# A change to a kernel

A Trainium2 kernel in Tile. Each change is traced through the code before it is run; then its result is given, and at the end why.

## The inputs

From the reference program:

~~~python
kernel_name = 'mk_flamingo_gated_d2_seqx_r4_36c070'
~~~

The reference program's inputs, by name, type and shape:

~~~text
x: float32 [8, 256, 512]
ctx_2048: float32 [8, 256, 512]
g_xattn: float32 [2]
g_ffn: float32 [2]
L0_ffn_w_gate_up: float32 [4096, 512]
L0_ffn_w_proj: float32 [512, 2048]
L1_xattn_q_w: float32 [512, 512]
L1_xattn_q_b: float32 [512]
L1_xattn_k_w: float32 [512, 512]
L1_xattn_k_b: float32 [512]
L1_xattn_v_w: float32 [512, 512]
L1_xattn_v_b: float32 [512]
L1_xattn_k_img_w: float32 [512, 512]
L1_xattn_k_img_b: float32 [512]
L1_xattn_v_img_w: float32 [512, 512]
L1_xattn_v_img_b: float32 [512]
L1_xattn_o_w: float32 [512, 512]
L1_xattn_o_b: float32 [512]
L1_xattn_norm_q_w: float32 [512]
L1_xattn_norm_k_w: float32 [512]
L1_xattn_norm_k_img_w: float32 [512]
L1_ffn_w_norm: float32 [512]
L1_ffn_w_gv: float32 [4096, 512]
L1_ffn_w_out: float32 [512, 2048]
~~~

## The kernel

This version passes the check below. Parts that the changes do not touch are left out, as marked.

~~~python
import math
from contextlib import ExitStack
import concourse.bass as bass
import concourse.tile as tile
from concourse import mybir
from concourse.masks import make_identity
from concourse._compat import with_exitstack
F32 = mybir.dt.float32
F16 = mybir.dt.float16
BF = mybir.dt.bfloat16
F8 = mybir.dt.float8e4
U8 = mybir.dt.uint8
AF = mybir.ActivationFunctionType
ALU = mybir.AluOpType
AX = mybir.AxisListType
PSUM = bass.MemoryType.PSUM
DRAM = bass.MemoryType.DRAM
P = 128
B, S, D = 8, 256, 512
NT = B * S // P
NH, HD = 16, 32
DC = D // P
HID = 4 * D
HC = HID // P
GROUP = 64
LN_EPS = 1e-5
MAGIC = 12582912.0
MIN_SCALE = 172 * 2.0**-34
QW = 1024
UP0 = 2.0**10
H0 = 2.0**-21
GATE0 = UP0 * D * 129 / 128
TOP = 60000.0
NEVER = -1e30
MP = 3
LAG = 3
AHEAD0 = 1
YB = 4
SR = 8
@with_exitstack
def flamingo_kernel(
    ctx: ExitStack,
    tc: tile.TileContext,
    x: bass.AP,
    cx: bass.AP,
    cxT: bass.AP,
    g_xattn: bass.AP,
    g_ffn: bass.AP,
    guT: bass.AP,
    projT: bass.AP,
    q_wT: bass.AP,
    k_wT: bass.AP,
    v_wT: bass.AP,
    o_wT: bass.AP,
    q_b: bass.AP,
    k_b: bass.AP,
    v_b: bass.AP,
    o_b: bass.AP,
    nq_w: bass.AP,
    nk_w: bass.AP,
    n_w: bass.AP,
# ... lines 62 to 64 left out
):
    nc = tc.nc
    xf = x.rearrange("b s d -> (b s) d")
    of = out.rearrange("b s d -> (b s) d")
    const = ctx.enter_context(tc.tile_pool(name="const", bufs=1))
    small = ctx.enter_context(tc.tile_pool(name="small", bufs=4))
    att = ctx.enter_context(tc.tile_pool(name="att", bufs=2))
    dram = ctx.enter_context(tc.tile_pool(name="dram", bufs=1, space=DRAM))
    ps = ctx.enter_context(tc.tile_pool(name="ps", bufs=1, space=PSUM))
    part_ps = {}
    def bank(tag, shape=(P, 512), dtype=F32, name=None):
        pool, n = part_ps[tag]
        return pool.tile(list(shape), dtype, tag=tag, name=name or tag, bufs=n)
    def banks(stack, name, **tags):
        pool = stack.enter_context(
            tc.tile_pool(name=name, bufs=1, space=PSUM, reuse_waits="tile")
        )
        part_ps.clear()
        part_ps.update({tag: (pool, n) for tag, n in tags.items()})
    def pair(shape, dtype=F32, name="s"):
        return ps.tile(list(shape), dtype, tag="s", name=name, bufs=2)
    xs = {}
    stage = {}
    def reach(i, n):
        assert stage.get(i, 0) == n - 1, (i, n)
        stage[i] = n
    def want(i, n):
        assert stage.get(i, 0) == n, (i, n)
    def load_x(i, pool):
        xs[i] = pool.tile([P, D], F32, tag=f"x{i}", name=f"x{i}", bufs=1)
        nc.sync.dma_start(out=xs[i], in_=xf[i * P : (i + 1) * P, :])
    gates = const.tile([P, 4], F32, name="gates")
    nc.scalar.dma_start(out=gates[:, 0:2], in_=g_xattn.partition_broadcast(P))
    nc.scalar.dma_start(out=gates[:, 2:4], in_=g_ffn.partition_broadcast(P))
    tg = const.tile([P, 4], F32, name="tg")
    nc.scalar.activation(tg, gates, AF.Tanh)
    hid = const.tile([P, 3], F32, name="hid")
    ident = const.tile([P, P], F32, name="ident")
    make_identity(nc, ident)
    ident_b = const.tile([P, P], BF, name="ident_b")
    make_identity(nc, ident_b)
    ones = const.tile([P, HD], F32, name="ones")
    nc.gpsimd.memset(ones, 1.0)
    row1 = const.tile([1, P], F32, name="row1")
    nc.gpsimd.memset(row1, 1.0)
    junk = const.tile([P, D], BF, name="junk")
    mhalf = const.tile([P, 4], F32, name="mhalf")
    nc.gpsimd.memset(mhalf, -0.5)
    blk = const.tile([P, P], BF, name="blk")
# ... lines 114 to 116 left out
    chosen = const.tile([P, DC], F32, name="chosen")
    nc.vector.tensor_reduce(
        chosen,
        ident.rearrange("p (r k g) -> p g r k", r=4, g=DC)[:, :, :, 0:MP],
        AX.XY,
        ALU.add,
    )
    sel = const.tile([P, DC, P], BF, name="sel")
    for g in range(DC):
        nc.vector.tensor_copy(sel[:, g, :], chosen[:, g : g + 1].broadcast_to([P, P]))
    pick = const.tile([P, DC, HD], F32, name="pick")
    nc.gpsimd.memset(pick, 0.0)
    for g in range(DC):
        nc.gpsimd.memset(pick[:, g, SR * g : SR * (g + 1)], 1.0)
    own = const.tile([P, HD], F32, name="own")
    nc.vector.tensor_reduce(own, ident.rearrange("p (r c) -> p c r", r=4), AX.X, ALU.add)
    def masks(name, sign, free):
        t = const.tile([P, 4, HD], F32, tag="mask_t", name="mask_t")
        nc.gpsimd.memset(t, NEVER)
        for base, step, mult in ((0, -HD, 1), (HD - 1, HD, -1)):
            nc.gpsimd.affine_select(
                out=t, in_=t, compare_op=ALU.is_ge, fill=0.0, base=base,
                pattern=[[step, 4], [0, HD]], channel_multiplier=mult,
            )
        nc.gpsimd.affine_select(
            out=t, in_=t, compare_op=ALU.is_ge, fill=0.0, base=-1,
            pattern=[[sign * HD, 4], [sign, HD]], channel_multiplier=-sign,
        )
        moving = const.tile([P, HD], F32, tag="mask_m", name="mask_m")
        nc.vector.tensor_reduce(moving, t.rearrange("p r c -> p c r"), AX.X, ALU.add)
        rest = const.tile([P, 1], F32, tag="mask_r", name="mask_r")
        nc.vector.tensor_scalar_mul(rest, own[:, free : free + 1], NEVER)
        out = const.tile([P, HD], BF, name=f"{name}_m")
        nc.vector.tensor_scalar_add(out, moving, rest)
        fixed = const.tile([P, 4, P], BF, name=f"{name}_f")
        nc.gpsimd.memset(fixed, 0.0)
        kept = slice(0, free) if free else slice(1, HD)
        for i in range(4):
            nc.vector.tensor_copy(fixed[:, i, HD * i + kept.start : HD * i + kept.stop], own[:, kept])
            far = slice(0, HD * i) if free else slice(HD * (i + 1), P)
            n = far.stop - far.start
            if n:
                nc.vector.tensor_copy(fixed[:, i, far], own[:, free : free + 1].broadcast_to([P, n]))
        return fixed, out
    mask_q = masks("mask_q", 1, HD - 1)
    mask_k = masks("mask_k", -1, 0)
    mz = []
    for k in range(2):
        mz.append(const.tile([P, 2, P], BF, name=f"mz{k}"))
        nc.gpsimd.memset(mz[k], 0.0)
    class Tensor:
        held = False
        last = None
        def kept(self, ins):
            if self.held:
                self.last = behind(ins, self.last)
            return ins
        def matmul(self, *args, **kwargs):
            return self.kept(nc.tensor.matmul(*args, **kwargs))
        def transpose(self, *args, **kwargs):
            return self.kept(nc.tensor.transpose(*args, **kwargs))
    pe = Tensor()
    exp = [None]
    def rsqrt(src, n, mult, add):
        t = small.tile([P, 4], F32, tag="rs_t", name="rs_t")
        nc.vector.tensor_scalar(t[:, :n], src, mult, add, ALU.mult, ALU.add)
        r = small.tile([P, 4], F32, tag="rs_r", name="rs_r")
        nc.gpsimd.tensor_tensor(r[:, :n], t[:, :n], mhalf[:, :n], ALU.pow)
        return r
    def moments(tiles):
        mv = small.tile([P, 2, 2], F32, tag="ln_mv", name="ln_mv")
        for i, t in enumerate(tiles):
            st = small.tile([P, 6], F32, tag="ln_st", name="ln_st")
            nc.vector.bn_stats(st, t)
            nc.vector.bn_aggr(mv[:, i, :], st)
        return mv
    def layernorm(tiles, pool, tag, square=1.0):
        n = len(tiles)
        mv = moments(tiles)
        nc.vector.tensor_scalar_mul(mv[:, :n, 0], mv[:, :n, 0], -1.0)
        r = rsqrt(mv[:, :n, 1], n, square, square * LN_EPS)
        ys = []
        for i, t in enumerate(tiles):
            y = pool.tile([P, D], F32, tag=tag, name=tag, bufs=YB)
            nc.gpsimd.tensor_scalar(y, t, mv[:, i, 0:1], r[:, i : i + 1], ALU.add, ALU.mult)
            ys.append(y)
        return ys
    def elementwise(engine, dst, a, b, op):
        (nc.vector if engine == "V" else nc.gpsimd).tensor_tensor(dst, a, b, op)
    def behind(ins, last):
        if last is not None:
            tc.add_manual_dep(
                ins.ins,
                last.ins.name,
                mybir.DependencyInfo(mybir.DependencyClass.NoSync, mybir.DependencyReason.DATA),
                reason="behind",
            )
        return ins
    class Row:
        last = None
        def matmul(self, *args, **kwargs):
            self.last = behind(pe.matmul(*args, **kwargs), self.last)
    def diagonal(s):
        return s.rearrange("p (b k) -> p b k", b=2)[:, :, 0:P]
    def masked(row, s, fixed, moving):
        for i in range(4):
            for r in HEADS:
                rows = slice(HD * r, HD * (r + 1))
                row.matmul(
                    diagonal(s[r // 2][:, r % 2, :])[:, :, HD * i : HD * (i + 1)],
                    lhsT=fixed[rows, i, :],
                    rhs=moving[rows].unsqueeze(1).broadcast_to([HD, 2, HD]),
                    start=(i == 0),
                    stop=False,
                    skip_group_check=True,
                )
    HEADS = (2, 3, 0, 1)
    def turned(srcs, dst):
        t = pair((P, 2, DC, P), name="turned")
        for i, src in enumerate(srcs):
            for c in range(DC):
                pe.transpose(t[:, i, c, :], src[:, c * P : (c + 1) * P], ident)
        nc.scalar.copy(dst.rearrange("p c (i t) -> p i c t", i=2), t)
    def linear(dst, srcT, i, w):
        for c in range(DC):
            pe.matmul(
                dst,
                lhsT=srcT[:, c, i * P : (i + 1) * P],
                rhs=w(c),
                start=(c == 0),
                stop=(c == DC - 1),
            )
    class Attention:
        n = 0
        def __init__(self, b):
            self.b = b
            self.done_steps = 0
            self.mz = mz[Attention.n % 2]
            Attention.n += 1
        def counted(self, first, steps):
            def run(f, n):
                assert self.done_steps == n, ("order", n)
                f()
                self.done_steps += 1
            return [lambda f=f, n=n: run(f, n) for n, f in enumerate(steps, first)]
        def new(self, tag, shape, dtype=F32, bufs=2):
            return att.tile([P, *shape], dtype, tag=tag, name=tag, bufs=bufs)
        def scores(self, g):
            if g == 0:
                self.nm = small.tile([P, 4, 2, DC], F32, tag="nm", name="nm", bufs=2)
            qT, kT = self.qT, self.kT
            s = [pair((P, 2, 512)) for _ in range(2)]
            at = (0, P if self.causal else S)
            to = (P if self.causal else S, S)
            row = Row()
            if self.causal:
                masked(row, s, *mask_q)
            for qb in range(2):
                for r in HEADS:
                    rows = slice(HD * r, HD * (r + 1))
                    row.matmul(
                        s[r // 2][:, r % 2, at[qb] : at[qb] + to[qb]],
                        lhsT=qT[rows, g, qb * P : (qb + 1) * P],
                        rhs=kT[rows, g, 0 : to[qb]],
                        start=not self.causal,
                        stop=True,
                        skip_group_check=self.causal,
                    )
            for j in (1, 0):
                nm = self.nm[:, 2 * j : 2 * j + 2, :, g]
                if self.causal:
                    for qb in range(2):
                        nc.vector.tensor_reduce(
                            nm[:, :, qb],
                            s[j][:, :, at[qb] : at[qb] + to[qb]],
                            AX.X,
                            ALU.max,
                            negate=True,
                        )
                else:
                    nc.vector.tensor_reduce(
                        nm, s[j].rearrange("p r (q k) -> p r q k", q=2), AX.X, ALU.max, negate=True
                    )
        def parts(self):
            part = self.mz.rearrange("p q (r k g) -> p k r q g", r=4, g=DC)
            rest = small.tile([P, 4, 2, DC], F32, tag="nmr", name="nmr", bufs=2)
            src = self.nm
            for k in range(MP):
                for q in range(2):
                    if k + 1 < MP:
# ... lines 307 to 311 left out
                        )
                    else:
                        nc.gpsimd.tensor_scalar(
                            part[:, k, :, q], src[:, :, q], 1.0, 0.0, ALU.mult, ALU.add
                        )
                src = rest
        def shift(self):
            t = pair((P, 2, P), BF, name="nt")
            for q in range(2):
                pe.transpose(t[:, q, :], self.mz[:, q, :], ident_b)
            self.nT = self.new("nT", [S], BF)
            nc.vector.tensor_copy(self.nT, t.rearrange("p q t -> p (q t)"))
        def exps(self, g):
            qT, kT, nT = self.qT, self.kT, self.nT
            s = [pair((P, 2, 512)) for _ in range(2)]
            at = (0, S)
            q0 = (0, P if self.causal else 0)
            row = Row()
            if self.causal:
                masked(row, s, *mask_k)
            for kb in range(2):
                w = S - q0[kb]
                for r in HEADS:
                    rows = slice(HD * r, HD * (r + 1))
                    row.matmul(
                        s[r // 2][:, r % 2, at[kb] : at[kb] + w],
                        lhsT=kT[rows, g, kb * P : (kb + 1) * P],
                        rhs=qT[rows, g, q0[kb] : S],
                        start=not self.causal,
                        stop=False,
                        skip_group_check=self.causal,
                    )
                for r in HEADS:
                    rows = slice(HD * r, HD * (r + 1))
                    row.matmul(
                        s[r // 2][:, r % 2, at[kb] : at[kb] + w],
                        lhsT=sel[rows, g, :],
                        rhs=nT[rows, q0[kb] : S],
                        start=False,
                        stop=True,
                        skip_group_check=self.causal,
                    )
            n = at[1] + S - q0[1]
            self.p = [self.new("p", [2, n], bufs=4) for _ in range(2)]
            for j in (1, 0):
                exp[0] = nc.scalar.activation(self.p[j], s[j][:, :, 0:n], AF.Exp)
            self.at, self.q0 = at, q0
        def weigh(self, g, p):
            at, q0 = self.at, self.q0
            o = bank("o", (P, 2, S))
            for k in range(2):
                for kb in range(2):
                    for r in range(4):
                        h = 4 * g + r
                        pe.matmul(
                            o[HD * r : HD * (r + 1), k, q0[kb] : S],
                            lhsT=pick[:, g, :] if k else self.v[:, kb, h * HD : (h + 1) * HD],
                            rhs=p[r // 2][:, r % 2, at[kb] : at[kb] + S - q0[kb]],
                            start=(kb == 0),
                            stop=(kb == 1),
                            skip_group_check=self.causal,
                        )
            if g == 0:
                self.oT = self.new("oT", [DC + 2, S], bufs=1)
                self.sums = self.oT[:, DC, :]
            behind = DC + (g > 0)
            nc.scalar.copy(self.oT[:, g : behind + 1 : behind - g], o)
            if g > 0:
                nc.gpsimd.tensor_tensor(self.sums, self.sums, self.oT[:, behind, :], ALU.add)
        def looks(self):
            return self.counted(
                self.nready,
                [*(lambda g=g: self.scores(g) for g in range(DC)), self.parts, self.shift],
            )
        def weighs(self, late=False):
            def exps(g):
                self.exps(g)
                ps[g] = self.p
            ps = {}
            steps = [lambda: exps(0)]
            for g in range(DC):
                if g + 1 < DC:
                    steps.append(lambda g=g: exps(g + 1))
                steps.append(lambda g=g: self.weigh(g, ps.pop(g)))
            if late:
                steps[5:7] = steps[6], steps[5]
            return self.counted(self.nready + DC + 2, steps)
        def finish(self, steps):
            return self.counted(self.nready + 3 * DC + 2, steps)
    class Attention0(Attention):
        causal = True
        nready = 3
        def ready(self):
            def load():
                self.kT = self.new("kT", [DC, S])
                nc.sync.dma_start(out=self.kT, in_=cxT[self.b].rearrange("(c p) s -> p c s", p=P))
                self.v = self.new("v", [2, D])
                nc.sync.dma_start(out=self.v, in_=cx[self.b].rearrange("(k p) d -> p k d", p=P))
            def norm():
                rows = [xs[2 * self.b], xs[2 * self.b + 1]]
                self.y = layernorm(rows, att, "y", float(HD))
            def turn():
                self.qT = self.new("qT", [DC, S])
                turned(self.y, self.qT)
            return self.counted(0, [load, norm, turn])
        def done(self):
            def add():
                t = pair((P, 2, D), name="back")
                sums = bank("o", (P, 2, P), name="sums")
                for i in range(2):
                    rows = slice(i * P, (i + 1) * P)
                    for c in range(DC):
                        pe.transpose(
                            t[:, i, c * P : (c + 1) * P], self.oT[:, c, rows], ident
                        )
                    pe.transpose(sums[:, i, :], self.sums[:, rows], ident)
                inv = small.tile([P, 2, DC, 4], F32, tag="inv", name="inv", bufs=2)
                nc.vector.reciprocal(
                    inv, sums.rearrange("p i (r g e) -> p i g r e", r=4, g=DC)[:, :, :, :, 0]
                )
                for i in range(2):
                    xt = xs[2 * self.b + i]
                    w = self.oT[:, 2 * i : 2 * i + 2, :].rearrange("p c t -> p (c t)")
                    nc.vector.tensor_tensor(
                        w.rearrange("p (h c) -> p h c", h=NH),
                        t[:, i, :].rearrange("p (h c) -> p h c", h=NH),
                        inv[:, i].rearrange("p g r -> p (g r)").unsqueeze(2).broadcast_to([P, NH, HD]),
                        ALU.mult,
                    )
                    nc.vector.scalar_tensor_tensor(
                        xt, w, tg[:, 0:1], xt, ALU.mult, ALU.add
                    )
                    reach(2 * self.b + i, 1)
            return self.finish([add])
    def load_w(pool, name, wT):
        w = pool.tile([P, DC, D], F32, tag=f"w{name}", name=f"w{name}", bufs=1)
        nc.sync.dma_start(out=w, in_=wT.rearrange("(c p) o -> p c o", p=P))
        return w
    def load_row(pool, name, row, tag=None, bufs=1):
        t = pool.tile([P, D], F32, tag=tag or f"r{name}", name=f"r{name}", bufs=bufs)
        nc.scalar.dma_start(out=t, in_=row.partition_broadcast(P))
        return t
    def timeline(*jobs):
        steps = []
        for j, (a, z, job) in enumerate(jobs):
            steps += [(a + (z - a) * (n + 0.5) / len(job), j, step) for n, step in enumerate(job)]
        for _, _, step in sorted(steps, key=lambda e: e[:2]):
            step()
    def at(b, *steps):
        return [(b + n / 16, b + n / 16, [step]) for n, step in steps]
    kd1 = [dram.tile([P, DC * S], F32, name=f"kd1_{b}") for b in range(B)]
    vd1 = [dram.tile([P, 2 * D], F32, name=f"vd1_{b}") for b in range(B)]
    gvq = [[dram.tile([P, HID], U8, name=f"gvq{c}{k}") for k in range(2)] for c in range(DC)]
    outq = [dram.tile([P, 4 * D], U8, name=f"outq{c}") for c in range(4)]
    x0 = ctx.enter_context(tc.tile_pool(name="x0", bufs=1))
    w0ctx = ExitStack()
    w0p = w0ctx.enter_context(tc.tile_pool(name="w0", bufs=1))
    wpr = [w0p.tile([P, 2 * D], BF, tag=f"pr{c}", name=f"pr{c}") for c in range(HC // 2)]
    wgu = [w0p.tile([P, 2 * HID], BF, tag=f"gu{c}", name=f"gu{c}") for c in range(DC)]
    f0 = w0ctx.enter_context(tc.tile_pool(name="f0", bufs=2))
# ... lines 472 to 480 left out
    NGU = 2 * HID * DC // D
    smax = w0p.tile([P, D], BF, name="smax")
    nc.gpsimd.memset(smax, 0.0)
    def scale0():
        top = small.tile([P, 2], F32, tag="top", name="top")
        nc.vector.tensor_reduce(top[:, 0:1], smax, AX.X, ALU.max)
        t = bank("mean", (P, P), name="top_t")
        pe.transpose(t[0:1, :], top[:, 0:1], ident)
        nc.vector.tensor_reduce(top[0:1, 1:2], t[0:1, :], AX.X, ALU.max)
        nc.vector.tensor_scalar(top[0:1, 1:2], top[0:1, 1:2], GATE0 * (2 / TOP) ** 0.5, None, ALU.mult)
        nc.vector.tensor_tensor(top[0:1, 1:2], top[0:1, 1:2], top[0:1, 1:2], ALU.mult)
        t = bank("mean", (P, 1), name="top_b")
        pe.matmul(t, lhsT=row1, rhs=top[0:1, 1:2], start=True, stop=True)
        nc.vector.reciprocal(hid[:, 0:1], t)
        nc.vector.tensor_scalar(hid[:, 1:2], t, H0, None, ALU.mult)
        nc.vector.tensor_tensor(hid[:, 2:3], hid[:, 1:2], tg[:, 2:3], ALU.mult)
    ws = {}
    AHEAD = 2
    def load0(u, work):
        if u < len(units0):
            ws[u] = work.tile([P, D], F32, tag="w", name="w", bufs=3)
            nc.sync.dma_start(out=ws[u], in_=units0[u][0])
    def quantize0(u, work):
        load0(u + AHEAD, work)
        w, dst = ws.pop(u), units0[u][1]
        a, sign, s, m = (
            work.tile([P, D], BF, tag=tag, name=tag, bufs=4) for tag in ("a", "sg", "s", "m")
# ... lines 508 to 510 left out
        mean = bank("mean")
        pe.matmul(mean, lhsT=blk, rhs=a, start=True, stop=True)
        nc.scalar.copy(s, mean)
        nc.vector.tensor_scalar_max(s, s, MIN_SCALE)
# ... lines 515 to 521 left out
    def normed(src, w, bias, nw, dst, pool, tag, out2):
        st = {}
        def first(i):
            if i == 0:
                st["ss"] = small.tile([P, 2], F32, tag="ss", name="ss")
                st["t"] = []
                st["out"] = out2()
            t = pool.tile([P, D], F32, tag=tag, name="lin", bufs=YB if tag == "y" else 2)
            out = st["out"](i)
            linear(out, src(), i, w)
            nc.vector.tensor_tensor(t, out, bias(), ALU.add)
            nc.scalar.activation(junk, t, AF.Square, accum_out=st["ss"][:, i : i + 1])
            st["t"].append(t)
        def scale():
            r = rsqrt(st["ss"], 2, 1.0 / D, 1e-6)
            for i, t in enumerate(st["t"]):
                if nw is None:
                    nc.gpsimd.tensor_scalar(t, t, r[:, i : i + 1], 0.0, ALU.mult, ALU.add)
                else:
                    nc.vector.scalar_tensor_tensor(t, t, r[:, i : i + 1], nw(), ALU.mult, ALU.mult)
        def turn():
            turned(st["t"], dst())
        return [lambda: first(0), lambda: first(1), scale, turn]
    def lin_banks():
        t = [bank("lin"), None]
        def get(i):
            if t[i] is None:
                t[i] = bank("lin")
            return t[i]
        return get
    def lin_out():
        if "py" in part_ps:
            return lambda i: bank("py", name="lin")
        t = pair((P, 2, D), name="lin2")
        return lambda i: t[:, i, :]
    def keys_values(b, prep):
        st = {}
        def load():
            st["cT"] = prep.tile([P, DC, S], F32, tag="cT", name="cT", bufs=2)
            nc.sync.dma_start(out=st["cT"], in_=cxT[b].rearrange("(c p) s -> p c s", p=P))
        def new_keys():
            st["k"] = prep.tile([P, DC, S], F32, tag="k1", name="k1", bufs=1)
            return st["k"]
        def store():
            nc.sync.dma_start(out=kd1[b], in_=st["k"].rearrange("p c t -> p (c t)"))
        def values(kb):
            if kb == 0:
                st["v"] = prep.tile([P, 2, D], F32, tag="v1", name="v1", bufs=1)
            pl = bank("lin")
            linear(pl, st["cT"], kb, lambda c: wv[:, c, :])
            nc.vector.tensor_tensor(st["v"][:, kb, :], pl, rvb, ALU.add)
            if kb == 1:
                nc.sync.dma_start(out=vd1[b], in_=st["v"].rearrange("p k d -> p (k d)"))
        keys = normed(
            lambda: st["cT"], lambda c: wk[c], lambda: rkb, None, new_keys, prep, "lin", lin_banks
        )
        return [load, *keys, store, lambda: values(0), lambda: values(1)]
    att0 = [Attention0(b) for b in range(B)]
    with ExitStack() as part:
        banks(part, "ps0", o=1, mean=1, lin=2)
        prep = part.enter_context(tc.tile_pool(name="prep", bufs=1, side="right"))
        kv = [step for b in range(B) for step in keys_values(b, prep)]
        wk = [prep.tile([P, D], F32, tag=f"wk{c}", name=f"wk{c}") for c in range(DC)]
# ... lines 585 to 594 left out
        load_x(3, x0)
        a, z = att0[0], att0[1]
        timeline(
            (0.0, 0.6, [lambda u=u: quantize0(u, prep) for u in range(len(units0))]),
            (0.7, 0.7, [scale0]),
            (0.0, 0.9, kv[1:]),
            (0.02, 0.1, a.ready()),
            (0.12, 0.3, a.looks()),
            (0.3, 0.6, a.weighs()),
            (0.6, 0.65, a.done()),
            (0.4, 0.5, z.ready()),
            (0.62, 0.8, z.looks()),
            (0.85, 1.0, z.weighs()),
        )
    block = {}
    class Feed0:
        def __init__(self, b):
            self.b = b
            self.hs = {}
            self.acc = [None, None]
        def ready(self):
            def norm():
                rows = [xs[2 * self.b], xs[2 * self.b + 1]]
                want(2 * self.b, 1)
                want(2 * self.b + 1, 1)
                self.y = layernorm(rows, att, "y", UP0**-2)
            def turn():
                self.xT = f0.tile([P, 2, 2 * DC, P], F16, tag="xT", name="xT", bufs=2)
                for i, y in enumerate(self.y):
                    pp = f0.tile([P, 2, D], F16, tag="yp", name="yp", bufs=1)
                    nc.scalar.copy(pp[:, 0], y)
                    nc.vector.tensor_tensor(pp[:, 1], y, pp[:, 0], ALU.subtract)
                    nc.sync.dma_start(
                        out=self.xT[:, i], in_=pp.rearrange("p h d -> p (h d)"), transpose=True
                    )
            return [norm, turn]
        def hidden(self, i, c):
            if c == 0:
                self.acc[i] = f0.tile([P, 2, P], F32, tag="acc", name="acc", bufs=2)
            gu = bank("gu", (P, 2, 2, P))
            for k in range(2):
                for half in range(2):
                    j = k * HID + (2 * c + half) * P
                    for dc in range(DC):
                        for part in range(2):
                            pe.matmul(
                                gu[:, k, half, :],
                                lhsT=wgu[dc][:, j : j + P],
                                rhs=self.xT[:, i, part * DC + dc, :],
                                start=(dc == 0 and part == 0),
                                stop=(dc == DC - 1 and part == 1),
                            )
            h = f0.tile([P, 2, P], F32, tag="h", name="h", bufs=3)
            block["A"] = nc.scalar.activation(h, gu[:, 0], AF.Tanh, scale=0.5 / UP0)
            nc.vector.scalar_tensor_tensor(h, h, 1.0, gu[:, 0], ALU.add, ALU.mult)
            nc.vector.scalar_tensor_tensor(h, h, hid[:, 0:1], gu[:, 1], ALU.mult, ALU.mult)
            hs = f0.tile([P, 2, 2, P], F16, tag="hs", name="hs", bufs=5)
            nc.scalar.copy(hs[:, 0], h)
            elementwise("VP"[c % 2], hs[:, 1], h, hs[:, 0], ALU.subtract)
            sq = self.acc[i] if c == 0 else h
            nc.scalar.activation(sq, h, AF.Square, scale=hid[:, 1:2])
            if c > 0:
                block["P"] = nc.gpsimd.tensor_tensor(self.acc[i], self.acc[i], sq, ALU.add)
            if c == HC // 2 - 1:
                acc = self.acc[i]
                nc.gpsimd.tensor_tensor(acc[:, 0], acc[:, 0], acc[:, 1], ALU.add)
            return hs
        def project(self, c, hs):
            if c == 0:
                self.ys = bank("y")
            for half in range(2):
                for part in range(2):
                    pe.matmul(
                        self.ys,
                        lhsT=hs[:, part, half, :],
                        rhs=wpr[c][:, half * D : (half + 1) * D],
                        start=(c == 0 and half == 0 and part == 0),
                        stop=(c == HC // 2 - 1 and half == 1 and part == 1),
                    )
        def step(self, n):
            if n < HC:
                self.hs[n] = self.hidden(n // 8, n % 8)
            n -= LAG
            if n >= 0:
                if n % 8 == 7 - AHEAD0:
                    self.factor(n // 8)
                self.project(n % 8, self.hs.pop(n))
                if n % 8 == 7:
                    self.add(n // 8)
        def factor(self, i):
            ssq = bank("o", (P, 1), name="ssq")
            pe.matmul(ssq, lhsT=self.acc[i][:, 0], rhs=ones[:, 0:1], start=True, stop=True)
            r = rsqrt(ssq, 1, 1.0 / HID, 2.0**-23)
            rg = small.tile([P, 1], F32, tag="rgf", name="rgf")
            nc.vector.tensor_tensor(rg, r[:, 0:1], hid[:, 2:3], ALU.mult)
            self.rg = rg
        def add(self, i):
            xt = xs[2 * self.b + i]
            nc.vector.scalar_tensor_tensor(xt, self.ys, self.rg, xt, ALU.mult, ALU.add)
            reach(2 * self.b + i, 2)
        def chunks(self):
            return [lambda n=n: self.step(n) for n in range(HC + LAG)]
    units1 = [
        (gvT[c * P : (c + 1) * P, j : j + QW], gvq[c][j // HID][:, j % HID : j % HID + QW], 0)
        for c in range(DC)
        for j in range(0, 2 * HID, QW)
    ] + [
        (
            outT[2 * c * P : 2 * (c + 1) * P, :].rearrange("(a p) d -> p a d", p=P),
# ... lines 704 to 709 left out
    l1sum = const.tile([P, n1], F32, name="l1sum")
    winv = const.tile([P, 2], F32, name="winv")
    wscale = const.tile([P, 2], F32, name="wscale")
    def load1(u):
        src = units1[u][0]
        w = q1.tile([P, QW], F32, tag="w1", name="w1", bufs=2)
        wv = w if len(src.shape) == 2 else w.rearrange("p (a d) -> p a d", d=D)
        nc.sync.dma_start(out=wv, in_=src)
        return w
    seen = [0, 0]
    left = []
    def measure1(u):
        seen[0] += 1
        w = load1(u)
        a = q1.tile([P, QW], BF, tag="q", name="a1", bufs=2)
        behind(nc.scalar.activation(a, w, AF.Abs, accum_out=l1sum[:, u : u + 1]), block["A"])
    def scales1():
        n = 2 * HID * DC // QW
        assert seen == [n1, 0]
        sums = small.tile([P, 2], F32, tag="wsum", name="wsum")
        nc.vector.tensor_reduce(sums[:, 0:1], l1sum[:, 0:n], AX.X, ALU.add)
        nc.vector.tensor_reduce(sums[:, 1:2], l1sum[:, n:], AX.X, ALU.add)
        total = bank("gu", (P, 2), name="total")
        square = q1.tile([P, P], F32, tag="q8", name="square", bufs=2)
        nc.gpsimd.memset(square, 1.0)
        pe.matmul(total, lhsT=square, rhs=sums, start=True, stop=True)
        for k, m in enumerate((2 * HID * D, HID * D)):
            nc.vector.tensor_scalar(
# ... lines 738 to 740 left out
    def quantize1(u):
        seen[1] += 1
        assert seen[0] == n1
        w = load1(u)
        _, dst, k = units1[u]
        ins = nc.gpsimd.tensor_scalar(w, w, wscale[:, k : k + 1], MAGIC, ALU.mult, ALU.add)
        behind(ins, block["P"])
        hold1()
        q = q1.tile([P, QW], BF, tag="q", name="q1", bufs=2)
        nc.gpsimd.tensor_scalar(q, w, 1.0, -MAGIC, ALU.mult, ALU.add)
        def hold():
            q8 = q1.tile([P, QW], F8, tag="q8", name="q8", bufs=2)
            nc.vector.tensor_scalar(q8, q, 1.0, -1.0, ALU.min, ALU.max, saturate=False)
            nc.sync.dma_start(out=dst, in_=q8.bitcast(U8))
        left.append(hold)
    def hold1():
        while left:
            left.pop()()
    class Attention1(Attention):
        causal = False
        nready = 7
        def ready(self):
            def norm():
                rows = [xs[2 * self.b], xs[2 * self.b + 1]]
                want(2 * self.b, 2)
                want(2 * self.b + 1, 2)
                self.y = layernorm(rows, att, "y")
            def turn():
                self.xT = x2.tile([P, DC, S], F32, tag="xT1", name="xT1", bufs=1)
                turned(self.y, self.xT)
            def load():
                self.kT = self.new("kT", [DC, S])
                nc.sync.dma_start(out=self.kT.rearrange("p c t -> p (c t)"), in_=kd1[self.b])
                self.v = self.new("v", [2, D])
                nc.sync.dma_start(out=self.v.rearrange("p k d -> p (k d)"), in_=vd1[self.b])
            def new_queries():
                self.qT = self.new("qT", [DC, S])
                return self.qT
            queries = normed(
                lambda: self.xT, lambda c: wq[:, c, :], lambda: rqb, lambda: rnq,
                new_queries, att, "y", lin_out,
            )
            return self.counted(0, [norm, turn, load, *queries])
        def done(self):
            def invert():
                nc.vector.reciprocal(self.oT[:, DC + 1, :], self.sums)
            def divide(k):
                w = bank(("o", "py")[k], (P, 2, S), name="inv")
                for j in range(2):
                    pe.matmul(
                        w[:, j, :],
                        lhsT=spread[:, 2 * k + j, :],
                        rhs=self.oT[:, DC + 1, :],
                        start=True,
                        stop=True,
                    )
                cols = self.oT[:, 2 * k : 2 * k + 2, :]
                nc.vector.tensor_tensor(cols, cols, w, ALU.mult)
            def add(i):
                xt = xs[2 * self.b + i]
                nc.gpsimd.tensor_tensor(xt, xt, rob, ALU.add)
                t = bank(("o", "py")[i], name="proj")
                linear(t, self.oT, i, lambda c: wo[:, c, :])
                nc.vector.scalar_tensor_tensor(xt, t, tg[:, 1:2], xt, ALU.mult, ALU.add)
                reach(2 * self.b + i, 3)
            return self.finish([invert, *(lambda f=f, k=k: f(k) for f in (divide, add) for k in range(2))])
    att1 = [Attention1(b) for b in range(B)]
    x2 = ctx.enter_context(tc.tile_pool(name="x2", bufs=1, side="right", reuse_waits="tile"))
    wq = load_w(x2, "q", q_wT)
    rqb = load_row(x2, "qb", q_b)
    rnq = load_row(x2, "nq", nq_w)
    rnk = load_row(att, "nk", nk_w, "y", YB)
    nc.vector.scalar_tensor_tensor(rnq, rnq, HD**-0.5, rnk, ALU.mult, ALU.mult)
    with ExitStack() as part:
        banks(part, "ps1", o=1, gu=2, y=1)
        q1 = part.enter_context(tc.tile_pool(name="q1", bufs=1, side="right", reuse_waits="tile"))
        feed0 = [Feed0(b) for b in range(B)]
        def rows(b):
            load_x(2 * b, x2)
            load_x(2 * b + 1, x2)
        jobs = [
            (0.5, 3.0, [lambda u=u: measure1(u) for u in range(n1)]),
            (3.05, 3.05, [scales1]),
            (3.1, 6.5, [lambda u=u: quantize1(u) for u in range(n1)]),
            (6.6, 6.6, [hold1]),
        ]
        jobs += at(0, *zip((-5.0, -4.0), feed0[0].ready()), (-4.5, *att0[1].done()))
        for b in range(B):
            jobs += at(b, *((k, step) for k, step in enumerate(feed0[b].chunks())))
            if b == 0:
                jobs += at(b, *zip((4.4, 5.4), feed0[1].ready()))
            elif b + 1 < B:
                jobs += at(b, *zip((12.4, 13.4), feed0[b + 1].ready()))
        for n, a in enumerate([*att0[2:], *att1[:2]]):
            if n < B - 2:
                jobs += at(n, (-11.0, lambda n=n: rows(n + 2)))
                jobs += at(n, *zip((-4.8, -2.4, 4.2 if n == 0 else 0.2), a.ready()))
            else:
                jobs += at(n, *zip((-9.6, -7.6, -4.8, -3.7, -2.6, -2.5, 0.2), a.ready()))
            jobs += at(n, *zip((*((5.4, 7.2) if n == 0 else (1.2, 5.2)), 9.2, 10.4, 10.8, 14.6), a.looks()))
            if a is not att1[1]:
                jobs += at(n, *zip((15.3, 18.2, 19.2, 20.2, 22.2, 23.2, 24.2, 25.2), a.weighs()))
            if n < B - 2:
                jobs += at(n, (27.7, *a.done()))
        pe.held = True
        timeline(*jobs)
    w0ctx.close()
    banks(ctx, "ps2", o=1, gu=2, py=1)
    w1p = ctx.enter_context(tc.tile_pool(name="w1", bufs=1, reuse_waits="tile"))
    wo = load_w(w1p, "o", o_wT)
    rob = load_row(w1p, "ob", o_b)
    nc.vector.tensor_scalar_mul(rob, rob, tg[:, 1:2])
    nw = load_row(w1p, "nw", n_w)
    wgv = [[w1p.tile([P, HID], F8, tag=f"gv{c}{k}", name=f"gv{c}{k}") for k in range(2)] for c in range(DC)]
    wout = [w1p.tile([P, 4, D], F8, tag=f"ou{c}", name=f"ou{c}") for c in range(4)]
    for c in range(DC):
        for k in range(2):
            nc.scalar.dma_start(out=wgv[c][k].bitcast(U8), in_=gvq[c][k])
    for c in range(4):
        nc.scalar.dma_start(out=wout[c].rearrange("p a d -> p (a d)").bitcast(U8), in_=outq[c])
    work = ctx.enter_context(tc.tile_pool(name="f1", bufs=2, reuse_waits="tile"))
    spread = w1p.tile([P, DC, P], F32, name="spread")
    for g in range(DC):
        nc.vector.tensor_copy(
            spread[:, g, :].rearrange("p (r c) -> p r c", r=4),
            ident.rearrange("p (r c) -> p r c", r=4)[:, :, SR * g : SR * g + 1].broadcast_to([P, 4, HD]),
        )
    whalf = w1p.tile([P, 1], F32, name="whalf")
    nc.vector.tensor_scalar_mul(whalf, winv[:, 0:1], 0.5)
    magic = w1p.tile([P, 1], F32, name="magic")
    nc.gpsimd.memset(magic, MAGIC)
    def scale8(amax):
        inv = small.tile([P, 1], F32, tag="s8i", name="s8i")
        nc.vector.tensor_scalar(inv, amax, 1e-5, 1.0 / 127.0, ALU.max, ALU.mult)
        sc = small.tile([P, 1], F32, tag="s8", name="s8")
        nc.vector.reciprocal(sc, inv)
        return sc, inv
    class Feed1:
        def __init__(self, i):
            self.i = i
        def ready(self):
            def norm():
                xt = xs[self.i]
                want(self.i, 3)
                mv = moments([xt])
                m, var = mv[:, 0, 0:1], mv[:, 0, 1:2]
                r = rsqrt(var, 1, 1.0, LN_EPS)[:, 0:1]
                nc.vector.tensor_scalar_mul(m, m, -1.0)
                y = work.tile([P, D], F32, tag="yr", name="yr", bufs=2)
                nc.gpsimd.tensor_scalar(y, xt, m, r, ALU.add, ALU.mult)
                v2 = small.tile([P, 1], F32, tag="v2", name="v2")
                nc.vector.scalar_tensor_tensor(v2, r, r, var, ALU.mult, ALU.mult)
                r2 = rsqrt(v2, 1, 1.0, 1e-5)[:, 0:1]
                z = work.tile([P, D], F32, tag="z", name="z", bufs=2)
                nc.gpsimd.tensor_tensor(z, y, nw, ALU.mult)
                amax = small.tile([P, 1], F32, tag="amax", name="amax")
                nc.vector.tensor_reduce(amax, z, AX.X, ALU.max, apply_absolute_value=True)
                nc.vector.tensor_tensor(amax, amax, r2, ALU.mult)
                sc, inv = scale8(amax)
                nc.vector.tensor_tensor(sc, sc, r2, ALU.mult)
                self.zq = work.tile([P, D], BF, tag="zq", name="zq", bufs=2)
                nc.vector.tensor_scalar(z, z, sc, MAGIC, ALU.mult, ALU.add)
                nc.vector.tensor_scalar_add(self.zq, z, -MAGIC)
                nc.gpsimd.tensor_scalar(y, y, tg[:, 3:4], 0.0, ALU.mult, ALU.add)
                nc.gpsimd.tensor_tensor(xt, xt, y, ALU.add)
                self.back = small.tile([P, 3], F32, tag="back", name="back")
                back = self.back
                nc.gpsimd.tensor_tensor(back[:, 0:1], inv, winv[:, 0:1], ALU.mult)
                nc.gpsimd.tensor_tensor(back[:, 1:2], inv, whalf, ALU.mult)
                nc.gpsimd.tensor_tensor(back[:, 2:3], back[:, 0:1], back[:, 1:2], ALU.mult)
            def turn():
                self.zT = work.tile([P, DC, P], BF, tag="zT", name="zT", bufs=3)
                nc.sync.dma_start(out=self.zT, in_=self.zq, transpose=True)
            return [norm, turn]
        def glu(self, k):
            if k == 0:
                self.u = work.tile([P, HID], F32, tag="u", name="u", bufs=2)
                self.amax = small.tile([P, HID // S // 2], F32, tag="umax", name="umax")
            if k % 2 == 0:
                self.gv = work.tile([P, 2, 2, S], F32, tag="gv", name="gv", bufs=2)
            gu = bank("gu", (P, 2, S))
            for half in range(2):
                for c in range(DC):
                    pe.matmul(
                        gu[:, half, :],
                        lhsT=self.zT[:, c, :],
# ... lines 927 to 931 left out
            if k % 2:
                g, v = (self.gv[:, half].rearrange("p k s -> p (k s)") for half in range(2))
                t = work.tile([P, 2 * S], F32, tag="t1", name="t1", bufs=2)
                nc.scalar.activation(t, g, AF.Tanh, scale=self.back[:, 1:2])
                nc.vector.scalar_tensor_tensor(t, t, 1.0, g, ALU.add, ALU.mult)
                cols = self.u[:, (k - 1) * S : (k + 1) * S]
# ... lines 938 to 941 left out
        def glus(self):
            return [lambda k=k: self.glu(k) for k in range(HID // S)]
        def scale(self):
            amax = small.tile([P, 1], F32, tag="amax", name="amax")
            nc.vector.tensor_reduce(amax, self.amax, AX.X, ALU.max)
            nc.vector.tensor_tensor(amax, amax, self.back[:, 2:3], ALU.mult)
            sc, self.inv = scale8(amax)
            nc.vector.tensor_tensor(sc, sc, self.back[:, 2:3], ALU.mult)
            self.uq = work.tile([P, HID], BF, tag="uq", name="uq", bufs=1)
            return sc
        def product(self, py, c):
            pe.matmul(
                py,
                lhsT=self.uT[:, c, :],
                rhs=wout[c // 4][:, c % 4, :],
                start=(c == 0),
                stop=(c == HC - 1),
            )
        def store(self, py):
            g = small.tile([P, 1], F32, tag="g3", name="g3")
            nc.vector.tensor_scalar(g, self.inv, winv[:, 1:2], tg[:, 3:4], ALU.mult, ALU.mult)
            xt, i = xs[self.i], self.i
            nc.vector.scalar_tensor_tensor(xt, py, g, xt, ALU.mult, ALU.add)
            nc.sync.dma_start(out=of[i * P : (i + 1) * P, :], in_=xt)
        def done(self):
            def quantize():
                sc = self.scale()
                for k in range(2):
                    cols = slice(k * 1024, (k + 1) * 1024)
                    u = self.u[:, cols]
                    behind(nc.scalar.activation(u, u, AF.Identity, bias=magic, scale=sc), exp[0])
                    nc.gpsimd.tensor_scalar(self.uq[:, cols], u, 1.0, -MAGIC, ALU.mult, ALU.add)
            def turn(k):
                if k == 0:
                    self.uT = work.tile([P, HC, P], BF, tag="uT", name="uT", bufs=2)
                nc.sync.dma_start(
                    out=self.uT[:, 8 * k : 8 * (k + 1), :],
                    in_=self.uq[:, 8 * k * P : 8 * (k + 1) * P],
                    transpose=True,
                )
            def project(k):
                if k == 0:
                    self.py = bank(("o", "py")[self.i % 2], name="py")
                for c in range(8 * k, 8 * (k + 1)):
                    self.product(self.py, c)
                if k:
                    self.store(self.py)
            return [quantize, *(lambda f=f, k=k: f(k) for f in (turn, project) for k in range(2))]
        def last(self):
            sc = self.scale()
            self.uT = work.tile([P, HC, P], BF, tag="uT", name="uT", bufs=2)
# ... lines 993 to 1009 left out
    jobs = []
# ... lines 1011 to 1035 left out
_PLAIN = {
# ... lines 1037 to 1048 left out
_TURNED = {
# ... lines 1050 to 1059 left out
def kernel(**inputs):
# ... lines 1061 to 1067 left out
    for name, of in (_PLAIN | _TURNED).items():
# ... lines 1069 to 1073 left out
        args[name] = nc.dram_tensor(
            f"in_{name}_dram", a.shape, _mybir.dt.from_np(a.dtype), kind="ExternalInput"
        ).ap()
    args["out"] = nc.dram_tensor("out_0_dram", (B, S, D), F32, kind="ExternalOutput").ap()
# ... lines 1078 to 1082 left out
~~~

## The check

Each version is built for the chip and then run in the instruction-level simulator with its race detector on. The run must end, and the outputs must be finite and agree with the reference within bounds. A version can fail by a data race, a semaphore race, a deadlock, NaN or inf, wrong values, a read of memory that it has not written, or a refusal by the build. The simulator fills memory that was never written with NaN and refuses most reads of bytes that still belong to an earlier tile. Tile gives a tile its slot at its first write; tiles of one tag take their slots in the order in which the code first writes them, while other ready work may be reordered; a deadlock over slots is found when the kernel is built.

## Change 1, to the kernel above

~~~diff
--- before.py
+++ after.py
@@ -34,7 +34,6 @@
 NEVER = -1e30
 MP = 3
 LAG = 3
-AHEAD0 = 1
 YB = 4
 SR = 8
 @with_exitstack
@@ -415,34 +414,37 @@
                 turned(self.y, self.qT)
             return self.counted(0, [load, norm, turn])
         def done(self):
-            def add():
-                t = pair((P, 2, D), name="back")
+            st = {}
+            def divide():
                 sums = bank("o", (P, 2, P), name="sums")
                 for i in range(2):
-                    rows = slice(i * P, (i + 1) * P)
-                    for c in range(DC):
-                        pe.transpose(
-                            t[:, i, c * P : (c + 1) * P], self.oT[:, c, rows], ident
-                        )
-                    pe.transpose(sums[:, i, :], self.sums[:, rows], ident)
-                inv = small.tile([P, 2, DC, 4], F32, tag="inv", name="inv", bufs=2)
+                    pe.transpose(sums[:, i, :], self.sums[:, i * P : (i + 1) * P], ident)
+                st["inv"] = small.tile([P, 2, DC, 4], F32, tag="inv", name="inv", bufs=2)
                 nc.vector.reciprocal(
-                    inv, sums.rearrange("p i (r g e) -> p i g r e", r=4, g=DC)[:, :, :, :, 0]
+                    st["inv"], sums.rearrange("p i (r g e) -> p i g r e", r=4, g=DC)[:, :, :, :, 0]
                 )
-                for i in range(2):
-                    xt = xs[2 * self.b + i]
-                    w = self.oT[:, 2 * i : 2 * i + 2, :].rearrange("p c t -> p (c t)")
-                    nc.vector.tensor_tensor(
-                        w.rearrange("p (h c) -> p h c", h=NH),
-                        t[:, i, :].rearrange("p (h c) -> p h c", h=NH),
-                        inv[:, i].rearrange("p g r -> p (g r)").unsqueeze(2).broadcast_to([P, NH, HD]),
-                        ALU.mult,
+            def add(i):
+                if i == 0:
+                    st["t"] = pair((P, 2, D), name="back")
+                t = st["t"]
+                for c in range(DC):
+                    pe.transpose(
+                        t[:, i, c * P : (c + 1) * P], self.oT[:, c, i * P : (i + 1) * P], ident
                     )
-                    nc.vector.scalar_tensor_tensor(
-                        xt, w, tg[:, 0:1], xt, ALU.mult, ALU.add
-                    )
-                    reach(2 * self.b + i, 1)
-            return self.finish([add])
+                if i == 0:
+                    divide()
+                inv = st["inv"]
+                xt = xs[2 * self.b + i]
+                w = att.tile([P, D], F32, tag="y", name="w", bufs=YB)
+                nc.vector.tensor_tensor(
+                    w.rearrange("p (h c) -> p h c", h=NH),
+                    t[:, i, :].rearrange("p (h c) -> p h c", h=NH),
+                    inv[:, i].rearrange("p g r -> p (g r)").unsqueeze(2).broadcast_to([P, NH, HD]),
+                    ALU.mult,
+                )
+                nc.vector.scalar_tensor_tensor(xt, w, tg[:, 0:1], xt, ALU.mult, ALU.add)
+                reach(2 * self.b + i, 1)
+            return self.finish([lambda: add(0), lambda: add(1)])
     def load_w(pool, name, wT):
         w = pool.tile([P, DC, D], F32, tag=f"w{name}", name=f"w{name}", bufs=1)
         nc.sync.dma_start(out=w, in_=wT.rearrange("(c p) o -> p c o", p=P))
@@ -676,7 +678,7 @@
                 self.hs[n] = self.hidden(n // 8, n % 8)
             n -= LAG
             if n >= 0:
-                if n % 8 == 7 - AHEAD0:
+                if n % 8 == 7:
                     self.factor(n // 8)
                 self.project(n % 8, self.hs.pop(n))
                 if n % 8 == 7:
@@ -824,24 +826,24 @@
             (3.1, 6.5, [lambda u=u: quantize1(u) for u in range(n1)]),
             (6.6, 6.6, [hold1]),
         ]
-        jobs += at(0, *zip((-5.0, -4.0), feed0[0].ready()), (-4.5, *att0[1].done()))
+        jobs += at(0, *zip((-5.0, -4.0), feed0[0].ready()), *zip((-4.5, -4.4), att0[1].done()))
         for b in range(B):
             jobs += at(b, *((k, step) for k, step in enumerate(feed0[b].chunks())))
             if b == 0:
                 jobs += at(b, *zip((4.4, 5.4), feed0[1].ready()))
             elif b + 1 < B:
-                jobs += at(b, *zip((12.4, 13.4), feed0[b + 1].ready()))
+                jobs += at(b, *zip((11.7, 12.7), feed0[b + 1].ready()))
         for n, a in enumerate([*att0[2:], *att1[:2]]):
             if n < B - 2:
                 jobs += at(n, (-11.0, lambda n=n: rows(n + 2)))
-                jobs += at(n, *zip((-4.8, -2.4, 4.2 if n == 0 else 0.2), a.ready()))
+                jobs += at(n, *zip((-4.8, -2.4, 4.2 if n == 0 else 1.2), a.ready()))
             else:
-                jobs += at(n, *zip((-9.6, -7.6, -4.8, -3.7, -2.6, -2.5, 0.2), a.ready()))
-            jobs += at(n, *zip((*((5.4, 7.2) if n == 0 else (1.2, 5.2)), 9.2, 10.4, 10.8, 14.6), a.looks()))
+                jobs += at(n, *zip((-9.6, -7.6, -4.8, -3.7, -2.6, -2.5, 1.2), a.ready()))
+            jobs += at(n, *zip((*((5.4, 7.2) if n == 0 else (3.3, 6.2)), 9.3, 12.4, 12.6, 14.6), a.looks()))
             if a is not att1[1]:
-                jobs += at(n, *zip((15.3, 18.2, 19.2, 20.2, 22.2, 23.2, 24.2, 25.2), a.weighs()))
+                jobs += at(n, *zip((15.3, 18.2, 19.2, 20.2, 21.2, 23.2, 24.2, 25.2), a.weighs()))
             if n < B - 2:
-                jobs += at(n, (27.7, *a.done()))
+                jobs += at(n, *zip((26.6, 27.6), a.done()))
         pe.held = True
         timeline(*jobs)
     w0ctx.close()
~~~

### Trace

1. The hunks, in the diff's order.
   - Constants: `AHEAD0` is removed. Its one printed use is the factor test.
   - `Attention0.done`: one step `add` becomes `add(0)` and `add(1)`, with `divide` called inside the first. This touches tag "s" (`back`, 2 slots), tag "o" (`sums`), `inv`, and a new `w` in the "y" tag of `att` (4 slots) in place of an overlay on `oT`.
   - `Feed0.step`: `factor` moves from n % 8 == 6 to n % 8 == 7. It touches "o", `acc` and `rg`.
   - Job times: `att0[1].done()` at -4.5 and -4.4; `feed0[b + 1].ready()` at 11.7 and 12.7; the last ready step at 1.2; looks at 3.3, 6.2, 9.3, 12.4, 12.6, 14.6; weighs step 5 at 21.2; done at 26.6 and 27.6.

2. New operands of `done`. `w` is an fp32 SBUF tile [128, 512], written by the vector multiply from `t[:, i, :]` in PSUM and `inv` in SBUF. That is one PSUM tensor input, which the Trainium skill's PSUM page allows for VectorE. `w` is then read with `tg[:, 0:1]`. `st["inv"]` is set by `divide()` when i == 0, before its first read, and `add(1)` reuses it. All four column blocks of `t[:, i]` are transposed before the multiply reads them. `oT` is no longer overwritten, so `add(1)` still finds unmodified `oT[:, c, 128:256]`. This closes.

3. Step counts. `finish` numbers from nready + 3*DC + 2 = 17. Looks use 3..8, and weighs use 9..16 (8 steps). The two done steps are 17 and 18, in order. The zip for weighs has 8 times for 8 steps, and the one for looks has 6 for 6. `reach(…, 1)` is called once per row tile. Closed.

4. `Feed0` ordering asserts. `att0[n + 2].done` ends at n + 27.6/16 = n + 1.725. `feed0[n + 2].ready` starts at (n + 1) + 11.7/16 = n + 1.73125. `want(…, 1)` holds by a narrow margin. For feed0[1], 4.4 is later than -4.4. Closed.

5. `factor` at n % 8 == 7. With LAG = 3 it runs at k = 10 and k = 18, before `project` and `add` of the same step. `rg` is set before `add` reads it. For i = 0, `acc[0]` finished at k = 7, and `acc[1]` begins at k = 8 in its other slot. "o" is taken by `ssq` at relative 10 and 18 (= 2 in the next block). The weigh steps sit at relative 3.2, 5.2, 8.2 and 9.2, and `sums` at 10.6. Each "o" tile is completely written and read within its own step, so one slot suffices. Closed.

6. First section, splitting `done`. `a.done()` in (0.6, 0.65) runs at 0.6125 and 0.6375. `z.looks()` in (0.62, 0.8) has its first step at 0.62 + 0.18/12 = 0.635. So `scores(0)` of z falls between `add(0)` and `add(1)` while `back` holds one of the two "s" slots. Does that lock? `scores` needs two "s" tiles, and the second waits for `back`, whose last accessors are in `add(1)`. Here `pe.held` is still False, so the transposes of `add(1)` carry no edge behind the score matmuls. `back` already has its slot, so these transposes are ready work that may go first. The only chain is `Row`, inside `scores`. No cycle is forced here.

7. Second section: `pe.held = True` precedes `timeline(*jobs)`. From here each `pe` instruction gets `behind(ins, self.last)`, so PE work follows code order exactly. Any multi-step "s" tile is now critical: no step between its first and last access may need both "s" slots. There are two such tiles: `back` across done, and `lin2` across the two `first` steps.

8. `back` with held PE. It is live from relative 26.6 to 27.6 of n, which is 10.6 to 11.6 of n + 1. The looks of n + 1 are at 9.3 and 12.4, and the weighs of n are over at 25.2. The ready steps of n + 2 start at 27.2 with `load`, which is DMA only. For att1[0] (n = 6), the load is at 91.2, between 90.6 and 91.6, also without PE. For att1[1], the load at 107.2 lies between 106.6 and 107.6 likewise. For `att0[1]`, nothing that uses "s" lies between -4.5 and -4.4. No "s" tile comes between. Closed.

9. `lin2` with held PE. `lin_out` says `if "py" in part_ps`, but the section is opened with `banks(part, "ps1", o=1, gu=2, y=1)`, so it takes `t = pair((P, 2, D), name="lin2")`, tag "s". `first(0)` writes `t[:, 0, :]` and `first(1)` writes `t[:, 1, :]`. For `att1[0]`, n = 6, the seven ready times pair with [norm, turn, load, first0, first1, scale, turn]. `first(0)` is at 6 - 3.7/16 = 5.76875 and `first(1)` at 6 - 2.6/16 = 5.8375.

10. What now lies between these? The looks of n = 5 (`att0[7]`) have `scores(3)` at 5 + 12.4/16 = 5.775. That is inside the interval. Before the change it was 5 + 10.4/16 = 5.65, outside it, with no other score or exps step inside: the weighs of n = 4 were at 64 + 25.2 = 89.2 at the latest, and `first(0)` at 92.3.

11. Run it by hand. `first(0)`: `lin2` takes one of the two "s" slots. `scores(3)`: `s = [pair(...), pair(...)]`. HEADS = (2, 3, 0, 1), so `s[1]` is written first and takes the other slot. The first matmul for r = 0 writes `s[0]`, which needs the slot of `lin2`. That slot is freed only after all accessors of `lin2`, including the matmuls of `first(1)` and the vector add that reads them. Those matmuls carry a chain edge behind the last PE instruction of `scores(3)`, which comes after the `s[0]` write.

12. Could the slot of `s[1]` free instead? Its reader is the `tensor_reduce` for j = 1, which needs the later matmuls of `s[1]` (masked i = 1..3 and the products). These are ordered by `Row` and the held chain after the blocked `s[0]` write. So neither slot frees, and the cycle is closed: `s[0]` write → release of `lin2` → `first(1)` → `s[0]` write. Unlike step 6, reordering cannot resolve it. The left-out lines of `scores` are only a partial omission; the printed allocations and writes already decide this.

13. The same pattern repeats for `att1[1]`: `first(0)` at 108.3, `scores(3)` of n = 6 at 108.4, `first(1)` at 109.4.

14. The "y" tag. Each `w` is short-lived in its own step. Feed tiles at 11.7 are turned at 12.7, and normalised attention tiles come at 13.6. No further lock is needed for the verdict.

15. Weighing. The split of `done` itself stays consistent, and no value or read fault was found. The lock over tag "s" in step 11 does not depend on schedule luck, because the PE order is fixed by edges. It should be met when the kernel is built, before any simulation. The forecast is a deadlock over PSUM slots.

Verdict before the run: it deadlocks (chance of passing: 4 in 100).

### Result

The version deadlocked.

~~~text
DeadlockException: Deadlock detected!
Tile kT_10571 (needed by I-10572, InstDMACopy from kernel.py::775) is waiting for a slot of tag 'kT' (without tag= or offset=, a tile's tag is its name) of pool 'att' (bufs=2); all of that tag's slots are held by kT_8060, kT_9342.
Tile v_10573 (needed by I-10574, InstDMACopy from kernel.py::777) is waiting for a slot of tag 'v' (without tag= or offset=, a tile's tag is its name) of pool 'att' (bufs=2); all of that tag's slots are held by v_8062, v_9344.
Tile s_9432 (needed by I-9436, InstMatmult from kernel.py::174) is waiting for a slot of tag 's' (without tag= or offset=, a tile's tag is its name) of pool 'ps' (bufs=2); all of that tag's slots are held by lin2_9424, s_9433.
Tile w1_9889 (needed by I-9890, InstDMACopy from kernel.py::719) is waiting for a slot of tag 'w1' (without tag= or offset=, a tile's tag is its name) of pool 'q1' (bufs=2); all of that tag's slots are held by w1_9541, w1_9731.
If the tiles on a line above must be live at the same time, raise bufs= for their tag or give some of them another tag.
  line 1080, in kernel: with _tile.TileContext(nc, schedule_with_timeline_sim=True) as tc:
~~~

## Trying a fix

Steps 9 to 12 found it. `s_9432` is the `s[0]` of `scores(3)` of `att0[7]`. The slots of tag 's' are held by `lin2_9424` of `att1[0]` and by `s_9433`, its `s[1]`. The repair tried here keeps 12.4 outside the `first(0)` to `first(1)` interval. The kT, v and w1 lines likely follow.

~~~diff
--- before.py
+++ after.py
@@ -839,5 +839,5 @@
                 jobs += at(n, *zip((-4.8, -2.4, 4.2 if n == 0 else 1.2), a.ready()))
             else:
-                jobs += at(n, *zip((-9.6, -7.6, -4.8, -3.7, -2.6, -2.5, 1.2), a.ready()))
+                jobs += at(n, *zip((-9.6, -7.6, -4.8, -3.5, -2.6, -2.5, 1.2), a.ready()))
             jobs += at(n, *zip((*((5.4, 7.2) if n == 0 else (3.3, 6.2)), 9.3, 12.4, 12.6, 14.6), a.looks()))
             if a is not att1[1]:
~~~

`first(0)` now lies at 12.5 of the block before, after `scores(3)` at 12.4. Up to `first(1)` at 13.4 only `parts`, a feed turn by DMA, chunk 13 and quantizing steps remain, and none takes tag 's'. Both `att1` jobs share the line. In the second section tag 'y' peaks at three of four slots. The left-out last section may hide a second fault, but its attention steps are unchanged, so a pass is likely. Chance of passing: 86 in 100.

The patched version passed the check.

The run confirms that ordering `first(0)` after `scores(3)` is enough for both `att1` jobs; the patched version was not run on a chip. It cures the fault and gives up only the order in which `first(0)` preceded `scores(3)`; the change keeps its own times. The forecast is wrong that quantizing steps remain between `first(0)` and `first(1)`. The shapes give 24 units, 16 of `gvT` and 8 of `outT`, though the line that sets `n1` is left out. For n = 6 the nearest quantizing steps then lie at 91.53 and 93.8 sixteenths, outside 92.5 to 93.4. For n = 7 they all lie before 6.5, ahead of `first(0)` at 6.78. The conclusion stands, since no quantizing step takes tag `s`. No other printed place needs mending.

## Why change 1 failed

A tile that lives across two steps must not have between them a step that needs every slot of its tag, when one fixed PE order puts the tile's last accesses after that step. The rule comes from `bufs=2` in `pair` and from `pe.held = True`; the message confirms the slot holders. Before the change `scores(3)` stood at 10.4, that is at 90.4 sixteenths, ahead of `first(0)` at 92.3, and only that order protected these lines.

On a chip. The build stops while the instructions are being ordered, so no program exists and nothing reaches a chip.

The trace in hindsight. Steps 9 to 12 decided it, and recounting 92.3, 92.4, 93.4 and 108.3, 108.4, 109.4 confirms the times. One loose step: 14 says "normalised attention tiles come at 13.6"; that holds for `att0` only. For `att1` the norm is at -9.6, relative 6.4, and its `lin` tiles, also tag `y`, start at 12.3 and 13.4, the first at 12.5 in the patched version. The patched version's pass, with the size of tag `y` unchanged, settles that doubt for the check, and with it the tight `want` margin in step 4 and the split `done` in steps 6 and 8. Step 12 is wrong that `scores` has left-out lines: it is printed whole, and the nearest omission is in `parts`. This does not weaken the argument.

To carry over. When step times move in a kernel that forces one PE order, list each PSUM tile that lives across two steps, and check that no step between them needs every slot of its tag.
